# Moving the convolution halo copies and the RMS-norm scaling from the Vector engine to the Scalar engine, with new semaphore counts

A Trainium2 kernel in raw Bass, reviewed for correctness before it was run.

## The reference

~~~python
import numpy as np
import jax
import jax.numpy as jnp
def _softmax(x, axis=-1):
    return jax.nn.softmax(x, axis=axis)
def _gelu(x):
    return jax.nn.gelu(x, approximate=True)
def _silu(x):
    return jax.nn.silu(x)
def _sigmoid(x):
    return jax.nn.sigmoid(x)
def _layernorm(x, axis=-1, eps=1e-05):
    m = jnp.mean(x, axis=axis, keepdims=True)
    v = jnp.var(x, axis=axis, keepdims=True)
    return (x - m) / jnp.sqrt(v + eps)
def _scatter_add(tgt, idx, src, axis=0):
    return tgt.at[idx].add(src)
def _segment_sum(src, seg, n):
    return jax.ops.segment_sum(src, seg, n)
kernel_name = 'mk_prb_d1_jaxref_r4_1b7da6'
def setup_inputs(seed: int=0):
    np.random.seed(seed)
    _w = jnp.asarray
    def _L0_attn_setup():
        import jax, jax.numpy as jnp
        import numpy as np
        from jax import lax
        H = 64
        P = 64
        N = 128
        G = 8
        K = 4
        D_MODEL = 1024
        I = H * P
        GN = G * N
        CONV_DIM = I + 2 * GN
        PROJ = I + CONV_DIM + H
        EPS = 1e-05
        GROUP_SIZE = I // G
        def _reference_tuple_inner(hidden_states, in_proj_w, conv_weight, conv_bias, dt_bias, A_log, D, norm_weight, out_proj_w):
            B, L, _ = hidden_states.shape
            proj = jnp.einsum('bld,pd->blp', hidden_states, in_proj_w)
            gate = proj[..., :I]
            hbc = proj[..., I:I + CONV_DIM]
            dt = proj[..., -H:]
            pad = jnp.pad(hbc, ((0, 0), (K - 1, 0), (0, 0)))
            conv = conv_bias
            for k in range(K):
                conv = conv + pad[:, k:k + L, :] * conv_weight[:, k]
            xBC = jax.nn.silu(conv)
            x = xBC[..., :I].reshape(B, L, H, P)
            Bm = xBC[..., I:I + GN].reshape(B, L, G, N)
            Cm = xBC[..., I + GN:].reshape(B, L, G, N)
            hpg = H // G
            B_h = jnp.repeat(Bm, hpg, axis=2)
            C_h = jnp.repeat(Cm, hpg, axis=2)
            dt_p = jax.nn.softplus(dt + dt_bias)
            A = -jnp.exp(A_log)
            dA = jnp.exp(dt_p * A)
            dtx = dt_p[..., None] * x
            def step(state, inp):
                dA_t, dtx_t, B_t, C_t = inp
                state = state * dA_t[..., None, None] + dtx_t[..., None] * B_t[:, :, None, :]
                y_t = jnp.einsum('bhpn,bhn->bhp', state, C_t)
                return (state, y_t)
            xs = (jnp.moveaxis(dA, 1, 0), jnp.moveaxis(dtx, 1, 0), jnp.moveaxis(B_h, 1, 0), jnp.moveaxis(C_h, 1, 0))
            state0 = jnp.zeros((B, H, P, N), jnp.float32)
            final_state, ys = lax.scan(step, state0, xs)
            y = jnp.moveaxis(ys, 0, 1) + x * D[None, None, :, None]
            y = y.reshape(B, L, I)
            yg = y.reshape(B, L, G, GROUP_SIZE)
            var = jnp.mean(yg * yg, axis=-1, keepdims=True)
            yn = (yg * lax.rsqrt(var + EPS)).reshape(B, L, I) * norm_weight
            yn = yn * jax.nn.silu(gate)
            out = jnp.einsum('bli,di->bld', yn, out_proj_w)
            conv_state_new = jnp.moveaxis(hbc[:, L - (K - 1):, :], 1, 2)
            return (out, conv_state_new, final_state)
        key = jax.random.key(seed)
        ks = jax.random.split(key, 6)
        B, L = (2, 512)
        s = 0.02
        return {'hidden_states': jax.random.normal(ks[0], (B, L, D_MODEL), jnp.float32), 'in_proj_w': jax.random.normal(ks[1], (PROJ, D_MODEL), jnp.float32) * s, 'conv_weight': jax.random.normal(ks[2], (CONV_DIM, K), jnp.float32) * s, 'conv_bias': jnp.zeros((CONV_DIM,), jnp.float32), 'dt_bias': jnp.ones((H,), jnp.float32), 'A_log': jnp.log(jnp.arange(1, H + 1, dtype=jnp.float32)), 'D': jnp.ones((H,), jnp.float32), 'norm_weight': jnp.ones((I,), jnp.float32), 'out_proj_w': jax.random.normal(ks[3], (D_MODEL, I), jnp.float32) * s}
    _L0_attn_in = _L0_attn_setup()
    def _L0_ffn_setup():
        import jax, jax.numpy as jnp
        import numpy as np
        NUM_EXPERTS = 8
        TOP_K = 2
        RANK = 16
        LORA_ALPHA = 32
        SCALING = LORA_ALPHA / RANK
        key = jax.random.key(seed)
        ks = jax.random.split(key, 6)
        B, S, D_IN, D_OUT = (4, 512, 1024, 1024)
        x = jax.random.normal(ks[0], (B, S, D_IN), dtype=jnp.float32)
        W_base = jax.random.normal(ks[1], (D_OUT, D_IN), dtype=jnp.float32) * 0.02
        b_base = jax.random.normal(ks[2], (D_OUT,), dtype=jnp.float32) * 0.02
        W_router = jax.random.normal(ks[3], (NUM_EXPERTS, D_IN), dtype=jnp.float32) * 0.02
        A = jax.random.normal(ks[4], (NUM_EXPERTS, RANK, D_IN), dtype=jnp.float32) * 0.02
        Bm = jax.random.normal(ks[5], (D_OUT, RANK), dtype=jnp.float32) * 0.02
        Bm = jnp.broadcast_to(Bm, (NUM_EXPERTS, D_OUT, RANK)) * jnp.arange(1, NUM_EXPERTS + 1, dtype=jnp.float32)[:, None, None] * 0.2
        return {'x': x, 'W_base': W_base, 'b_base': b_base, 'W_router': W_router, 'A': A, 'B': Bm}
    _L0_ffn_in = _L0_ffn_setup()
    _d = {'L0_attn_hidden_states': _L0_attn_in['hidden_states'], 'L0_attn_in_proj_w': _L0_attn_in['in_proj_w'], 'L0_attn_conv_weight': _L0_attn_in['conv_weight'], 'L0_attn_conv_bias': _L0_attn_in['conv_bias'], 'L0_attn_dt_bias': _L0_attn_in['dt_bias'], 'L0_attn_A_log': _L0_attn_in['A_log'], 'L0_attn_D': _L0_attn_in['D'], 'L0_attn_norm_weight': _L0_attn_in['norm_weight'], 'L0_attn_out_proj_w': _L0_attn_in['out_proj_w'], 'L0_ffn_W_base': _L0_ffn_in['W_base'], 'L0_ffn_b_base': _L0_ffn_in['b_base'], 'L0_ffn_W_router': _L0_ffn_in['W_router'], 'L0_ffn_A': _L0_ffn_in['A'], 'L0_ffn_B': _L0_ffn_in['B']}
    _x0 = _d['L0_attn_hidden_states']
    _d['L0_attn_hidden_states'] = jax.random.normal(jax.random.fold_in(jax.random.key(seed), 1), (1, 2048, 1024), dtype=_x0.dtype)
    del _x0
    return _d
def reference(L0_attn_hidden_states, L0_attn_in_proj_w, L0_attn_conv_weight, L0_attn_conv_bias, L0_attn_dt_bias, L0_attn_A_log, L0_attn_D, L0_attn_norm_weight, L0_attn_out_proj_w, L0_ffn_W_base, L0_ffn_b_base, L0_ffn_W_router, L0_ffn_A, L0_ffn_B):
    def _L0_attn_ref(hidden_states, in_proj_w, conv_weight, conv_bias, dt_bias, A_log, D, norm_weight, out_proj_w):
        import jax, jax.numpy as jnp
        import numpy as np
        from jax import lax
        H = 64
        P = 64
        N = 128
        G = 8
        K = 4
        D_MODEL = 1024
        I = H * P
        GN = G * N
        CONV_DIM = I + 2 * GN
        PROJ = I + CONV_DIM + H
        EPS = 1e-05
        GROUP_SIZE = I // G
        def _reference_tuple_inner(hidden_states, in_proj_w, conv_weight, conv_bias, dt_bias, A_log, D, norm_weight, out_proj_w):
            B, L, _ = hidden_states.shape
            proj = jnp.einsum('bld,pd->blp', hidden_states, in_proj_w)
            gate = proj[..., :I]
            hbc = proj[..., I:I + CONV_DIM]
            dt = proj[..., -H:]
            pad = jnp.pad(hbc, ((0, 0), (K - 1, 0), (0, 0)))
            conv = conv_bias
            for k in range(K):
                conv = conv + pad[:, k:k + L, :] * conv_weight[:, k]
            xBC = jax.nn.silu(conv)
            x = xBC[..., :I].reshape(B, L, H, P)
            Bm = xBC[..., I:I + GN].reshape(B, L, G, N)
            Cm = xBC[..., I + GN:].reshape(B, L, G, N)
            hpg = H // G
            B_h = jnp.repeat(Bm, hpg, axis=2)
            C_h = jnp.repeat(Cm, hpg, axis=2)
            dt_p = jax.nn.softplus(dt + dt_bias)
            A = -jnp.exp(A_log)
            dA = jnp.exp(dt_p * A)
            dtx = dt_p[..., None] * x
            def step(state, inp):
                dA_t, dtx_t, B_t, C_t = inp
                state = state * dA_t[..., None, None] + dtx_t[..., None] * B_t[:, :, None, :]
                y_t = jnp.einsum('bhpn,bhn->bhp', state, C_t)
                return (state, y_t)
            xs = (jnp.moveaxis(dA, 1, 0), jnp.moveaxis(dtx, 1, 0), jnp.moveaxis(B_h, 1, 0), jnp.moveaxis(C_h, 1, 0))
            state0 = jnp.zeros((B, H, P, N), jnp.float32)
            final_state, ys = lax.scan(step, state0, xs)
            y = jnp.moveaxis(ys, 0, 1) + x * D[None, None, :, None]
            y = y.reshape(B, L, I)
            yg = y.reshape(B, L, G, GROUP_SIZE)
            var = jnp.mean(yg * yg, axis=-1, keepdims=True)
            yn = (yg * lax.rsqrt(var + EPS)).reshape(B, L, I) * norm_weight
            yn = yn * jax.nn.silu(gate)
            out = jnp.einsum('bli,di->bld', yn, out_proj_w)
            conv_state_new = jnp.moveaxis(hbc[:, L - (K - 1):, :], 1, 2)
            return (out, conv_state_new, final_state)
        return _reference_tuple_inner(hidden_states, in_proj_w, conv_weight, conv_bias, dt_bias, A_log, D, norm_weight, out_proj_w)[0]
    def _L0_ffn_ref(x, W_base, b_base, W_router, A, B):
        import jax, jax.numpy as jnp
        import numpy as np
        NUM_EXPERTS = 8
        TOP_K = 2
        RANK = 16
        LORA_ALPHA = 32
        SCALING = LORA_ALPHA / RANK
        bs, seq, d_in = x.shape
        T = bs * seq
        xf = x.reshape(T, d_in)
        base = xf @ W_base.T + b_base
        logits = xf @ W_router.T
        rw, sel = jax.lax.top_k(logits, TOP_K)
        rw = jax.nn.softmax(rw, axis=-1)
        onehot = jax.nn.one_hot(sel, NUM_EXPERTS, dtype=rw.dtype)
        w = jnp.einsum('tk,tke->te', rw, onehot)
        h = jnp.einsum('td,erd->ter', xf, A)
        lora = jnp.einsum('ter,te,eor->to', h, w, B) * SCALING
        return (base + lora).reshape(bs, seq, -1)
    x = L0_attn_hidden_states
    xn = _layernorm(x, axis=-1)
    x = x + _L0_attn_ref(xn, L0_attn_in_proj_w, L0_attn_conv_weight, L0_attn_conv_bias, L0_attn_dt_bias, L0_attn_A_log, L0_attn_D, L0_attn_norm_weight, L0_attn_out_proj_w) + _L0_ffn_ref(xn, L0_ffn_W_base, L0_ffn_b_base, L0_ffn_W_router, L0_ffn_A, L0_ffn_B)
    return x
_drawn_inputs = setup_inputs
def setup_inputs(seed=0):
    import zlib
    import numpy as np
    out = dict(_drawn_inputs(seed))
    spreads = {'L0_attn_conv_bias': (0.0, 0.1),
     'L0_attn_dt_bias': (1.0, 0.6),
     'L0_attn_D': (1.0, 0.2),
     'L0_attn_norm_weight': (1.0, 0.2)}
    factors = {'L0_attn_A_log': 8.0, 'L0_ffn_b_base': 3.958}
    for name, (base, spread) in spreads.items():
        noise = np.random.default_rng([zlib.crc32(name.encode()), seed]).standard_normal(out[name].shape)
        drawn = base * np.exp(spread * noise) if base else spread * noise
        out[name] = jnp.asarray(drawn.astype(out[name].dtype))
    for name, factor in factors.items():
        out[name] = (out[name] * factor).astype(out[name].dtype)
    return out
~~~

## The kernel before

This version passed the check below.

Parts that the change does not touch are left out, as marked.

~~~python
import concourse.bass as bass
from concourse import mybir
from contextlib import ExitStack
F32 = mybir.dt.float32
F32R = mybir.dt.float32r
U32 = mybir.dt.uint32
ALU = mybir.AluOpType
ACT = mybir.ActivationFunctionType
L, DM, H, P, N, G = 2048, 1024, 64, 64, 128, 8
I = H * P
HPG = H // G
GC = I // G
TB = 512
NQ = L // TB
Q = 128
NC = TB // Q
KD = DM // 128
XT = GC // 128
NSET = XT + 2
KZ = GC // 128
OT = DM // 128
NE, RANK = 8, 16
EPS = 1e-5
LOG_ZERO = -104.0
NCONST = NSET * 4 + NSET + XT
BIAS0, NORM0 = 4 * NSET, 5 * NSET
PER_G = 14
SLOTS = 1 + NSET + 10 + 6 * PER_G + 17 + 4
K_DT, K_FIRST = 0, 1
K_X = 11
K_OUT = 7
K_TAIL = 20
def k_gate(g_is_0, j):
    return (7 if g_is_0 else 3) + j
NO_GROUP = -1
N_MADE = 16
ACT_EV = 1 + NSET + G * XT + (G - 1) * NSET
DVE_EV = (G - 1) * OT + (1 + OT) + OT
PREPS = G + 1
S_STEPS = NC + 2
LN_STEPS = 4
CR_DENSE, CR_EVAC, CR_2, CR_Y = 4, 2, 2, 4
def layer_kernel(nc, x_tok, x_tr, w_slots, group_const, dt_bias, a_log, d_skip, b_base, lora_b, out_tr):
    ctx = ExitStack()
    with ctx:
        def sb(name, shape, dt=F32):
            return ctx.enter_context(nc.sbuf_tensor(name, shape, dt))
        def pb(name):
            return ctx.enter_context(nc.psum_tensor(name, [128, 512], F32))
        def sem(name):
            return ctx.enter_context(nc.semaphore(name))
# ... lines 52 to 57 left out
        BC = [sb(f"BC{i}", [128, 2, TB]) for i in range(2)]
        BT, CT = ([bc[:, i, :] for bc in BC] for i in range(2))
# ... lines 60 to 74 left out
        E = sb("E", [128, HPG, Q])
# ... lines 76 to 120 left out
        DT = H + NE
# ... lines 122 to 126 left out
        cum_dram = nc.dram_tensor("cum_scratch", [NC, H, Q], F32).ap()
        w_split = nc.dram_tensor("w_split", [2 * SLOTS, 128, 1024], F32).ap()
# ... lines 129 to 229 left out
        DT_ACT, DT_DVE, RT_DVE = 7, 19, 19
# ... lines 231 to 457 left out
        def _(act):
# ... lines 459 to 461 left out
            def split_hi(s, h):
                nc.scalar.activation(w_hl[s][:, h, 0, :], w_raw[s][:, 512 * h:512 * h + 512], ACT.Copy).then_inc(hi_done, 1)
            def ln_high(b, i, banks=ln_banks):
                for h in range(2):
# ... lines 466 to 487 left out
            def block_body(q, first_block, last_block):
# ... lines 489 to 500 left out
                            act.wait_ge(dense_done, dense_n(0, g, k, h))
                            act.wait_ge(w_stored[s][h], n * 16)
                            split_hi(s, h)
                def ev_conv(g, k, j, b, p):
                    r = j % 2
                    act.wait_ge(dense_done, dense_n(q, g if k >= K_X else 0, k, 1))
                    if j >= 2:
                        act.wait_ge(post, post_n(q, g + 1, j - 2))
                    elif k >= K_X:
                        act.wait_ge(gate_done, grp(q, g) * XT + (j + 2 + 1))
                    if j == 0:
                        act.wait_ge(consts_ready, q * PREPS + g + 2)
                    nc.scalar.activation(conv_in[r][:, 3:3 + TB], bank[b][:], ACT.Copy)
                    nc.scalar.activation(conv_u[r], bank[b][:], ACT.Identity, bias=const_g[p][:, BIAS0 + j:BIAS0 + j + 1],
                                         scale=const_g[p][:, 4 * j + 3:4 * j + 4]).then_inc(evac_act, 1)
                def tanh_conv(g, j):
                    act.wait_ge(taps, (post_n(q, g + 1, j)) * 4)
                    nc.scalar.activation(conv_in[j % 2][:, 0:TB], conv_u[j % 2], ACT.Tanh).then_inc(tanh_done, 1)
                def ev_gate(g, first, j, p):
                    k = k_gate(first, j)
                    b = (k if first else k - 4) % 2
                    act.wait_ge(dense_done, dense_n(q, g, k, 1))
                    if j < 2:
                        act.wait_ge(post, post_n(q, g, 4 + j))
                    else:
                        act.wait_ge(gate_done, grp(q, g) * XT + (j - 2 + 1))
                    if j == 0:
                        act.wait_ge(consts_ready, q * PREPS + g + 2)
                    nc.scalar.activation(conv_in[j % 2][:, 0:TB], bank[b][:], ACT.Tanh, scale=0.5)
                    nc.scalar.activation(conv_u[j % 2], bank[b][:], ACT.Copy,
                                         scale=const_g[p][:, NORM0 + j:NORM0 + j + 1]).then_inc(evac_act, 1)
                def load_cum(g, c):
                    act.dma_start(cum_b[c % 2][:], cum_dram[c, bass.ds(g * HPG, HPG), :].unsqueeze(0)
                                  .broadcast_to([128, HPG, Q])).then_inc(cumb_loaded[c % 2], 16)
                def chunk_1(g, p, c, last=False):
                    n = chunk(q, g, c)
                    act.wait_ge(xd_done, n + 1)
                    act.wait_ge(s1, n * 2 + 1)
                    nc.scalar.activation(x_ck[:], pX[:], ACT.Copy).then_inc(ck_evac, 1)
                    act.wait_ge(s1, n * 2 + 2)
                    nc.scalar.activation(B_hi[:], pCB[:, 0:N], ACT.Copy).then_inc(ck_evac, 1)
                    if not (first_block and c == 0):
                        nc.scalar.activation(C_hi[:], CT[p][:, c * Q:(c + 1) * Q], ACT.Copy)
                    if c == 0:
                        act.wait_ge(prep_done, q * PREPS + g + 2)
                    act.wait_ge(cumb_loaded[c % 2], (q * (2 * G) + g * 2 + (c // 2 + 1)) * 16)
                    for h in range(HPG):
                        ins = nc.scalar.activation(E[:, h, :], cum_b[c % 2][:, h, :], ACT.Relu, scale=-1.0,
                                                   bias=tok_g[:, 4 * NC + c, h:h + 1])
                        if h % 4 == 3:
                            ins.then_inc(relu_done, 1)
                    if not (first_block and c == 0):
                        act.wait_ge(s_upd, grp(q, g) * S_STEPS + (c + 1 + 1))
                        nc.scalar.activation(S_hi[:], S_cur[:], ACT.Copy).then_inc(cs_hi, 1)
                    for h in range(2):
                        act.wait_ge(relu_done, n * 2 + (h + 1))
                        nc.scalar.activation(E_flat[:, 512 * h:512 * h + 512], E_flat[:, 512 * h:512 * h + 512], ACT.Exp,
                                             scale=-1.0).then_inc(exp_done, 1)
                    if not (last_block and c == NC - 1):
                        act.wait_ge(xw_done, n * 2 + 2)
                        nc.scalar.activation(wx_hi[:], wx[:], ACT.Copy).then_inc(wx_hi_done, 1)
                    if c < 2:
                        load_cum(g, c + 2)
                    elif not last:
                        load_cum(g + 1, c - 2)
                def mean_square(g, c):
                    n = chunk(q, g, c)
                    act.wait_ge(y_step, n * 3 + (3 + CR_Y))
                    nc.scalar.activation(xD[:], y[:], ACT.Square, scale=float(GC) ** -0.5,
                                         accum_out=ssq[:]).then_inc(sq_done, 1)
                def z_high(g, c):
                    act.wait_ge(z_done, chunk(q, g, c) * 2 + (1 + 4))
                    nc.scalar.activation(z_hi[:, :, c * Q:(c + 1) * Q], z_t[:], ACT.Copy).then_inc(zhi_done, 1)
                split(0, K_DT)
                act.wait_ge(dense_done, dense_n(q, 0, K_DT, 1))
                nc.scalar.activation(dtT, bank[0][0:DT, :], ACT.Copy).then_inc(evac_act, 1)
                def first_unit(j):
                    split(0, K_FIRST + j)
                    if j >= 1:
                        tanh_conv(-1, j - 1)
                    ev_conv(-1, K_FIRST + j, j, (1 + j) % 2, 1)
                first_unit(0)
                act.wait_ge(dt_dve, q * DT_DVE + 1)
# ... lines 584 to 616 left out
                def router_copy():
                    act.wait_ge(wT_done, q + 1)
                    nc.scalar.activation(w_tok[:], pU[:], ACT.Copy).then_inc(w_tok_ready, 1)
                def group(g, p, first=False, last=False):
                    def gate_unit(j):
                        split(g, k_gate(first, j))
                        ev_gate(g, first, j, p)
                    def x_unit(j, z=None):
                        split(g, K_X + j)
                        if z is not None:
                            z_high(g, z)
                        if not last:
                            if j >= 1:
                                tanh_conv(g, j - 1)
                            ev_conv(g, K_X + j, j, (K_X + j) % 2, p)
                    def out_unit(m):
                        if not first:
                            split(g, K_OUT + m)
                    gate_unit(0)
                    gate_unit(1)
                    chunk_1(g, p, 0, last)
                    split(g, k_gate(first, 2))
                    if not first:
                        z_high(g - 1, 3)
                    ev_gate(g, first, 2, p)
                    gate_unit(3)
                    out_unit(0)
                    if first:
                        router_exp()
                    mean_square(g, 0)
                    chunk_1(g, p, 1, last)
                    out_unit(1)
# ... lines 649 to 666 left out
                        x_unit(j, 1 if j == x[1] else None)
                    mean_square(g, 2)
                    chunk_1(g, p, 3, last)
                    for j in range(x[2], x[3]):
                        x_unit(j)
                    if x[3] == x[4]:
                        z_high(g, 2)
                    for j in range(x[3], x[4]):
                        x_unit(j, 2 if j == x[3] else None)
                    mean_square(g, 3)
                    if last:
                        x_unit(7)
                        z_high(7, 3)
                        x_unit(8)
                    else:
                        tanh_conv(g, 5)
                group(0, 0, first=True)
                if first_block:
                    for g in range(1, G - 1):
                        group(g, g % 2)
                else:
                    with act.Fori(0, 3) as pair:
                        group(pair * 2 + 1, 1)
                        group(pair * 2 + 2, 0)
                group(7, 1, last=True)
                def store(m):
                    act.wait_ge(evac_dve, tail_n(q, 2 * m + 1))
                    act.dma_start(out_tr[bass.ds(q, 1), :, 2 * m:2 * m + 2, :].rearrange("b p o t -> (b p) o t"),
                                  acc[:, 2 * m:2 * m + 2, :]).then_inc(out_stored, 16)
# ... lines 696 to 713 left out
        def _(pe):
            pe.sem_inc(dense_done, CR_DENSE)
            pe.wait_ge(const_made, N_MADE)
            def ln_transpose(b, i, src=xn_next, banks=ln_banks):
                if src is xn_first and i < 2:
                    pe.wait_ge(xn_act_done, i + 1)
                elif src is xn_first:
                    pe.wait_ge(xn_done, 2 * (i - 1) + CR_2)
                else:
                    pe.wait_ge(xn_done, b * NC + (i + 1 + CR_2))
                for h in range(2):
                    if 2 * i + h >= len(banks):
# ... lines 726 to 732 left out
            def block_body(q, first_block, last_block):
# ... lines 734 to 741 left out
                def three(out, lhs, rhs, start, stop):
                    nc.tensor.matmul(out, lhs[0], rhs[0], start=start, stop=False)
                    nc.tensor.matmul(out, lhs[0], rhs[1], start=False, stop=False)
                    return nc.tensor.matmul(out, lhs[1], rhs[0], start=False, stop=stop)
                def in_unit(g, k, b, more=None):
                    for h in range(2):
                        weights(g, k, h)
# ... lines 749 to 766 left out
                def ffn_unit(j):
                    pe.wait_ge(evac_dve, out_n(q, 7, 6 + j) if j < 2 else ffn_n(q, j - 2))
                    more = None
                    if j >= 1:
                        def more():
                            pe.wait_ge(evac_dve, ffn_n(q, 0))
                            return nc.tensor.matmul(bank[(K_X + j) % 2][:], lora_sb[:, (j - 1) * 128:j * 128], w_tok[:],
                                                    start=False, stop=True)
                    in_unit(7, K_X + j, (K_X + j) % 2, more)
                def out_units(g, m, tail=False):
                    k = (K_TAIL if tail else K_OUT) + m
                    for h in range(2):
                        i = 2 * m + h
                        if i >= 2:
                            pe.wait_ge(evac_dve, tail_n(q, i - 2) if tail else out_n(q, g, i - 2))
                        elif tail:
                            pe.wait_ge(evac_dve, ffn_n(q, 7 + i))
                        else:
                            pe.wait_ge(evac_act, act_n(q, g, 2 + i))
                        if i == 0:
                            pe.wait_ge(z_done, chunk(q, g if tail else g - 1, 3) * 2 + (2 + 4))
                        weights(g, k, h)
                        b = ((K_TAIL if tail else 3) + i) % 2
# ... lines 790 to 792 left out
                def chunk_1(g, c, p):
                    n = chunk(q, g, c)
                    cs = slice(c * Q, (c + 1) * Q)
                    if c == 0:
                        pe.wait_ge(post, post_n(q, g, NSET - 1))
                    for j in range(XT):
                        mm = nc.tensor.transpose(pX[:, j * 128:(j + 1) * 128], xT[p][:, j, cs], ident[:])
# ... lines 800 to 802 left out
                def chunk_2(g, c, p):
                    n = chunk(q, g, c)
                    carried = not (first_block and c == 0)
                    if carried:
                        pe.wait_ge(cs_lo, carry_n(q, g, c, first_block))
                        pe.wait_ge(y_step, n * 3 - 2 + CR_Y)
                        three(pS[:], (C_hi[:], C_lo[:]), (S_hi[:], S_lo[:]), True, True).then_inc(s2, 1)
                    pe.wait_ge(y_step, n * 3 + (0 + CR_Y))
                    pe.wait_ge(xw_done, n * 2 + 1)
                    for h in range(HPG):
# ... lines 813 to 818 left out
                def chunk_2b(g, c, after_router=False):
                    n = chunk(q, g, c)
                    if last_block and c == NC - 1:
                        return
                    pe.wait_ge(bl_done, n + 1)
                    pe.wait_ge(wx_lo_done, upd_n(q, g, c, last_block))
                    pe.wait_ge(s_upd, grp(q, g) * S_STEPS + (c + 1 + (0 if first_block and c == 0 else 1)))
                    if after_router:
                        pe.wait_ge(w_tok_ready, q + 1)
                    three(pU[:], (B_hi[:], B_lo[:]), (wx_hi[:], wx_lo[:]), True, True).then_inc(st_done, 1)
                def chunk_3(g, c):
                    n = chunk(q, g, c)
                    pe.wait_ge(z_done, n * 2 + (4 - 1))
                    pe.wait_ge(yn_done, n + 1)
                    for j in range(XT):
                        mm = nc.tensor.transpose(pD0[:, j * 128:(j + 1) * 128], yn[c % 2][:, j * 128:(j + 1) * 128], ident[:])
                    mm.then_inc(s3, 1)
                def dt_slot(first_tile, end_tile):
                    pe.wait_ge(xn_lo_done, q * (2 * NC) + 2 * end_tile)
                    cols = slice(first_tile * 128, end_tile * 128)
                    for t in range(KD):
                        if t % 4 == 0:
                            weights(0, K_DT, t // 4)
                        mm = three(bank[0][0:DT, cols], w(K_DT, t, DT), (xn_hi[:, t, cols], xn_lo[:, t, cols]),
                                   t == 0, t == KD - 1)
                    return mm
                pe.wait_ge(evac_dve, q * DVE_EV + (-1 + CR_EVAC))
                if first_block:
                    dt_slot(0, NC // 2)
# ... lines 848 to 850 left out
                for j in range(NSET):
                    if j == 0:
                        pe.wait_ge(evac_dve, q * DVE_EV + (0 + CR_EVAC))
                    elif j == 1:
                        pe.wait_ge(evac_act, q * ACT_EV + (1 + CR_EVAC))
                    else:
                        pe.wait_ge(evac_act, act_n(q, -1, 4 + j - 2))
                    in_unit(0, K_FIRST + j, (1 + j) % 2)
                    if j == 0:
                        pe.wait_ge(evac_act, q * ACT_EV + (1 + CR_EVAC))
                        for i in range(NC):
                            mm = nc.tensor.matmul(pD0[:, i * DT:(i + 1) * DT], dtT[:, i * 128:(i + 1) * 128],
# ... lines 863 to 875 left out
                def router_transpose():
                    pe.wait_ge(rt_dve, q * RT_DVE + RT_DVE)
                    pe.wait_ge(s_upd, grp(q, G - 1) * S_STEPS + (1 + 1 + 1))
                    for i in range(NC):
                        mm = nc.tensor.transpose(pU[:, i * 128:(i + 1) * 128], w_tok[:, i * 128:(i + 1) * 128], ident[:])
# ... lines 881 to 943 left out
                    ln_transpose(q + 1, 2)
                out_units(7, 1, tail=True)
                if not last_block:
                    ln_transpose(q + 1, 3)
                out_units(7, 2, tail=True)
                out_units(7, 3, tail=True)
            block_body(0, True, False)
            with pe.Fori(1, NQ - 1) as q:
                block_body(q, False, False)
            block_body(NQ - 1, False, True)
        @block.vector
        def _(dve):
            for s, n in ((evac_dve, CR_EVAC), (xn_done, CR_2), (y_step, CR_Y), (z_done, 4), (s_upd, 1)):
                dve.sem_inc(s, n)
            def lo_second_half(s, n):
                dve.wait_ge(hi_done, n)
                nc.vector.tensor_tensor(w_hl[s][:, 1, 1, :], w_raw[s][:, 512:1024], w_hl[s][:, 1, 0, :].bitcast(F32),
                                        ALU.subtract).then_inc(lo1_done, 1)
            def ln_stats(b, i, src=x_next):
                dve.wait_ge(x_loaded[i], (b + 1) * 16)
                for h in range(2):
                    nc.vector.bn_stats(stats[:, i, h, :], src[i][:, 512 * h:512 * h + 512]).then_inc(ln_stat, 1)
                dve.wait_ge(ln_stat, (b * NC + i) * LN_STEPS + 2)
                nc.vector.tensor_tensor(ln_sync[:, i:i + 1], stats[:, i, 0, 1:2], stats[:, i, 1, 1:2], ALU.add)\
                    .then_inc(ln_stat, 1)
                nc.vector.bn_aggr(mv[:, i, :], stats[:, i, :, :].rearrange("p a b -> p (a b)")).then_inc(ln_stat, 1)
            def ln_apply(b, i):
# ... lines 971 to 973 left out
                nc.vector.tensor_scalar(xn_next[i], x_next[i], mv[:, i, 0:1], ln_r[:, i, 1:2],
                                        ALU.subtract, ALU.mult).then_inc(xn_done, 1)
            def ln_low(b, i, banks=ln_banks):
                for h in range(2):
# ... lines 978 to 985 left out
            def ln_apply_first(i):
                dve.wait_ge(ln_rstd, i * 2 + 2)
                nc.vector.tensor_scalar(xn_first[i], x_first[i], mv[:, i, 0:1], ln_r[:, i, 1:2],
                                        ALU.subtract, ALU.mult).then_inc(xn_done, 2)
            ln_apply_first(2)
            ln_apply_first(3)
            for i in range(NC):
                ln_low(0, i, ln_banks_first)
            dve.wait_ge(const_loaded, 96)
            nc.vector.tensor_scalar(consts[:], consts[:], 0.5, None, ALU.mult).then_inc(const_vec, 1)
            dve.wait_ge(const_act, 1)
            nc.vector.tensor_scalar(A_neg[:], A_neg[:], -1.0, None, ALU.mult).then_inc(const_vec, 1)
            dve.wait_ge(const_made, N_MADE)
            dve.wait_ge(const_vec, 2)
# ... lines 1000 to 1004 left out
            def block_body(q, first_block, last_block):
# ... lines 1006 to 1010 left out
                    if wait:
                        dve.wait_ge(dt_dve, q * DT_DVE + n_dt)
                def rt_step(ins, wait=True):
                    nonlocal n_rt
                    n_rt += 1
                    ins.then_inc(rt_dve, 1)
                    if wait:
                        dve.wait_ge(rt_dve, q * RT_DVE + n_rt)
                def lo(g, k):
                    if first_block:
                        lo_second_half(k % 2, g * (2 * PER_G) + (2 * (k + 2) + 2))
                def conv_taps(g, j, p):
                    r, n = j % 2, (post_n(q, g + 1, j) - 1) * 4
                    if j >= 2:
                        dve.wait_ge(post, post_n(q, g + 1, j - 2))
                    elif g is not NO_GROUP:
                        dve.wait_ge(gate_done, grp(q, g) * XT + (j + 2 + 1))
                    if j == 0:
                        dve.wait_ge(consts_ready, q * PREPS + (1 if g is NO_GROUP else g + 2))
                    nc.vector.tensor_copy(conv_in[r][:, 0:3], halo_in[:, j, :]).then_inc(taps, 1)
                    dve.wait_ge(evac_act, act_n(q, g, 4 + j))
                    nc.vector.tensor_copy(halo_out[:, j, :], conv_in[r][:, TB:TB + 3])
                    for t in range(3):
                        dve.wait_ge(taps, n + t + 1)
                        nc.vector.scalar_tensor_tensor(out=conv_u[r], in0=conv_in[r][:, t:t + TB],
                                                       scalar=const_g[p][:, 4 * j + t:4 * j + t + 1], in1=conv_u[r],
                                                       op0=ALU.mult, op1=ALU.add).then_inc(taps, 1)
                def silu(g, j, p):
                    dve.wait_ge(tanh_done, post_n(q, g + 1, j))
                    dst = xT[p][:, j, :] if j < XT else (BT, CT)[j - XT][p]
                    nc.vector.scalar_tensor_tensor(out=dst, in0=conv_in[j % 2][:, 0:TB], scalar=1.0, in1=conv_u[j % 2],
                                                   op0=ALU.add, op1=ALU.mult).then_inc(post, 1)
                def gate_tile(g, j, first):
                    if j == 0 and not first:
                        dve.wait_ge(z_done, chunk(q, g - 1, 3) * 2 + (1 + 4))
                    dve.wait_ge(evac_act, act_n(q, g, j))
                    nc.vector.scalar_tensor_tensor(out=gate[:, j, :], in0=conv_in[j % 2][:, 0:TB], scalar=1.0,
                                                   in1=conv_u[j % 2], op0=ALU.add, op1=ALU.mult).then_inc(gate_done, 1)
                def chunk_1(g, c):
                    n = chunk(q, g, c)
                    updates = not (last_block and c == NC - 1)
                    if c == 0:
                        dve.wait_ge(prep_done, q * PREPS + g + 2)
                    dve.wait_ge(ck_evac, n * 2 + 1)
                    nc.vector.tensor_tensor(heads(dtx[:]), heads(pX[:]), per_head(0, c), ALU.mult)\
# ... lines 1056 to 1058 left out
                    dve.wait_ge(ck_evac, n * 2 + 2)
                    nc.vector.tensor_tensor(CBm, pCB[:, N:N + Q], causal[:], ALU.mult).then_inc(cbm_done, 1)
                    nc.vector.tensor_tensor(B_lo[:], pCB[:, 0:N], B_hi[:].bitcast(F32), ALU.subtract).then_inc(bl_done, 1)
                    dve.wait_ge(cbm_done, n + 1)
                def masked(g, c):
                    n = chunk(q, g, c)
                    for h in range(2):
                        dve.wait_ge(exp_done, n * 2 + (h + 1))
                        nc.vector.tensor_tensor(E[:, 4 * h:4 * h + 4, :], E[:, 4 * h:4 * h + 4, :],
                                                CBm.unsqueeze(1).broadcast_to([128, 4, Q]), ALU.mult).then_inc(m_done, 1)
                def chunk_2(g, c):
                    n = chunk(q, g, c)
                    if first_block and c == 0:
                        dve.wait_ge(s2, n * 2 + 2)
                        dve.wait_ge(xd_done, n + 1 + 1)
                        nc.vector.tensor_tensor(y[:], pY[:], xD[:], ALU.add).then_inc(y_step, 3)
                        return
                    dve.wait_ge(s2, n * 2 + 1)
                    nc.vector.tensor_tensor(heads(y[:]), heads(pS[:]), per_head(2, c), ALU.mult).then_inc(y_step, 1)
                    dve.wait_ge(s2, n * 2 + 2)
                    dve.wait_ge(y_step, n * 3 + (1 + CR_Y))
                    nc.vector.tensor_tensor(y[:], y[:], pY[:], ALU.add).then_inc(y_step, 1)
                    dve.wait_ge(xd_done, n + 1 + 1)
                    dve.wait_ge(y_step, n * 3 + (2 + CR_Y))
                    nc.vector.tensor_tensor(y[:], y[:], xD[:], ALU.add).then_inc(y_step, 1)
                def normalize(g, c):
                    n = chunk(q, g, c)
                    dve.wait_ge(rstd_done, n * 2 + 2)
                    nc.vector.tensor_scalar(yn[c % 2][:], y[:], rstd[:, 1:2], None, ALU.mult).then_inc(yn_done, 1)
                def state(g, c):
                    if last_block and c == NC - 1:
                        return
                    dve.wait_ge(st_done, upd_n(q, g, c, last_block))
                    if first_block and c == 0:
                        dve.wait_ge(s_upd, grp(q, g) * S_STEPS + 1)
                        nc.vector.tensor_copy(S_cur[:], pU[:]).then_inc(s_upd, 2)
                        return
                    dve.wait_ge(sdec_done, dec_n(q, g, c, first_block, last_block))
                    nc.vector.tensor_tensor(S_cur[:], S_dec[:], pU[:], ALU.add)\
                        .then_inc(s_upd, 3 if last_block and c == NC - 2 else 1)
                def gated(g, c):
                    n = chunk(q, g, c)
                    if c == 0:
                        dve.wait_ge(gate_done, grp(q, g) * XT + XT)
                    dve.wait_ge(s3, n + 1)
                    nc.vector.tensor_tensor(z_t[:], pD0[:].rearrange("p (j t) -> p j t", j=XT),
                                            gate[:, :, c * Q:(c + 1) * Q], ALU.mult).then_inc(z_done, 1)
                def gated_lo(g, c):
                    n = chunk(q, g, c)
                    dve.wait_ge(zhi_done, n + 1)
                    cs = slice(c * Q, (c + 1) * Q)
                    nc.vector.tensor_tensor(z_lo[:, :, cs], z_t[:], z_hi[:, :, cs].bitcast(F32), ALU.subtract)\
                        .then_inc(z_done, 1)
                def out_adds(g, m, tail=False):
                    for h in range(2):
                        i = 2 * m + h
                        dve.wait_ge(dense_done, dense_n(q, g, (K_TAIL if tail else K_OUT) + m, h))
                        n = tail_n(q, i) if tail else out_n(q, g, i)
                        dve.wait_ge(evac_dve, n - 2)
                        b = ((K_TAIL if tail else 3) + i) % 2
                        nc.vector.tensor_tensor(acc[:, i, :], acc[:, i, :], bank[b][:], ALU.add).then_inc(evac_dve, 1)
                def ffn_evac(j):
                    b = (K_X + j) % 2
                    dve.wait_ge(dense_done, dense_n(q, 7, K_X + j, 1))
                    dve.wait_ge(evac_dve, ffn_n(q, j - 2))
                    if j == 0:
                        dve.wait_ge(w_tok_ready, q + 1)
                        nc.vector.tensor_tensor(w_tok[:], w_tok[:], bank[b][:], ALU.mult).then_inc(evac_dve, 1)
                    else:
                        nc.vector.scalar_tensor_tensor(out=acc[:, j - 1, :], in0=bank[b][:], scalar=bb[:, j - 1:j],
                                                       in1=acc[:, j - 1, :], op0=ALU.add, op1=ALU.add).then_inc(evac_dve, 1)
                def consts_next(g, p):
                    nc.vector.tensor_scalar(const_g[1 - p][:], consts[:, bass.ds(g + 2, 1), :].rearrange("p a c -> p (a c)"),
                                            1.0, None, ALU.mult).then_inc(consts_ready, 1)
                def prep(g):
                    nc.vector.tensor_scalar(tok_g[:], tok[:, :, bass.ds(g * HPG, HPG)], 1.0, None, ALU.mult)
# ... lines 1135 to 1137 left out
                    nc.vector.tensor_scalar(halo_in[:].rearrange("p j t -> p (j t)"),
                                            halo[:, bass.ds(g + 1, 1), :, :].rearrange("p a j t -> p (a j t)"),
                                            1.0, None, ALU.mult).then_inc(prep_done, 1)
                    if first_block:
                        return
                    dve.wait_ge(s_upd, grp(q, g) * S_STEPS + 1)
                    nc.vector.tensor_scalar(S_cur[:], S_all[:, bass.ds(g, 1), :].rearrange("p a c -> p (a c)"),
                                            1.0, None, ALU.mult).then_inc(s_upd, 1)
                def save_state(g):
                    if last_block:
                        return
                    dve.wait_ge(s_upd, grp(q, g) * S_STEPS + (5 + 1))
                    nc.vector.tensor_scalar(S_all[:, bass.ds(g, 1), :].rearrange("p a c -> p (a c)"), S_cur[:],
                                            1.0, None, ALU.mult).then_inc(s_upd, 1)
                nc.vector.tensor_copy(const_g[1][:], consts[:, 0, :]).then_inc(consts_ready, 1)
                nc.vector.tensor_copy(const_g[0][:], consts[:, 1, :]).then_inc(consts_ready, 1)
# ... lines 1154 to 1234 left out
                def group(g, p, first=False, last=False):
# ... lines 1236 to 1262 left out
                    if not first:
                        gated_lo(g - 1, 3)
                    gate_tile(g, 2, first)
                    lo(g, k_gate(first, 3))
                    chunk_2(g, 0)
                    gate_tile(g, 3, first)
                    out_unit(0)
                    state(g, 0)
                    if not last:
                        consts_next(g, p)
                    if first:
                        router_top()
                    normalize(g, 0)
                    chunk_1(g, 1)
                    out_unit(1)
                    masked(g, 1)
                    out_unit(2)
                    if first:
                        x_unit(0)
                    chunk_2(g, 1)
                    gated(g, 0)
                    out_unit(3)
                    state(g, 1)
                    if first:
                        x_unit(1)
                    normalize(g, 1)
                    gated_lo(g, 0)
                    chunk_1(g, 2)
                    masked(g, 2)
                    x = [2, 3] if first else [1, 2] if last else [0, 1]
                    if last:
                        x_unit(0)
                    x_unit(x[0])
                    if not first:
                        x_low(x[1])
                    chunk_2(g, 2)
                    gated(g, 1)
                    if first:
                        state(g, 2)
                        x_low(x[1])
                    x_conv(x[1])
                    gated_lo(g, 1)
                    if not first:
                        x_low(x[1] + 1)
                        state(g, 2)
                        x_conv(x[1] + 1)
                    normalize(g, 2)
                    chunk_1(g, 3)
                    masked(g, 3)
                    if last and not last_block:
                        ln_stats(q + 1, 0)
                        ln_stats(q + 1, 1)
                    x = [4, 5] if first or last else [3, 4]
                    x_unit(x[0])
                    if not first:
                        x_low(x[1])
                    if last and not last_block:
                        ln_apply(q + 1, 0)
                        ln_apply(q + 1, 1)
                    chunk_2(g, 3)
                    gated(g, 2)
                    if first:
                        state(g, 3)
                        x_low(x[1])
                    x_conv(x[1])
                    gated_lo(g, 2)
                    if not first:
                        x_low(x[1] + 1)
                        state(g, 3)
                        x_conv(x[1] + 1)
                    normalize(g, 3)
                    save_state(g)
                    if last:
                        x_unit(7)
                        if not last_block:
                            ln_stats(q + 1, 2)
                        gated(7, 3)
                        gated_lo(7, 3)
                        if not last_block:
                            ln_stats(q + 1, 3)
                        x_unit(8)
                    else:
                        silu(g, 5, 1 - p)
# ... lines 1346 to 1416 left out
def kernel(**inputs):
# ... lines 1418 to 1436 left out
    args = [nc.dram_tensor(n, v.shape, mybir.dt.from_np(v.dtype), kind="ExternalInput").ap() for n, v in arrays.items()]
    args.append(nc.dram_tensor("out_tr_dram", (NQ, 128, OT, TB), F32, kind="ExternalOutput").ap())
# ... lines 1439 to 1443 left out
~~~

## The change

The change takes small copies and one full-width multiply off the Vector engine. `ev_conv` on the Scalar engine now fills `conv_in[r][:, 0:3]` from `halo_in` and saves `halo_out` straight from the PSUM bank, so each convolution tile costs three `taps` increments instead of four. `normalize` becomes a Scalar `Copy` with `rstd` as its per-partition scale, placed where that engine already has work between the mean square and the next chunk. `yn_done` gains one starting credit, so that `chunk_2` can wait on it before it overwrites `y`.

~~~diff
--- before.py
+++ after.py
@@ -509,13 +509,16 @@
                     elif k >= K_X:
                         act.wait_ge(gate_done, grp(q, g) * XT + (j + 2 + 1))
                     if j == 0:
                         act.wait_ge(consts_ready, q * PREPS + g + 2)
+                        act.wait_ge(prep_done, q * PREPS + g + 2)
+                    nc.scalar.activation(conv_in[r][:, 0:3], halo_in[:, j, :], ACT.Copy)
                     nc.scalar.activation(conv_in[r][:, 3:3 + TB], bank[b][:], ACT.Copy)
+                    nc.scalar.activation(halo_out[:, j, :], bank[b][:, TB - 3:TB], ACT.Copy)
                     nc.scalar.activation(conv_u[r], bank[b][:], ACT.Identity, bias=const_g[p][:, BIAS0 + j:BIAS0 + j + 1],
                                          scale=const_g[p][:, 4 * j + 3:4 * j + 4]).then_inc(evac_act, 1)
                 def tanh_conv(g, j):
-                    act.wait_ge(taps, (post_n(q, g + 1, j)) * 4)
+                    act.wait_ge(taps, (post_n(q, g + 1, j)) * 3)
                     nc.scalar.activation(conv_in[j % 2][:, 0:TB], conv_u[j % 2], ACT.Tanh).then_inc(tanh_done, 1)
                 def ev_gate(g, first, j, p):
                     k = k_gate(first, j)
                     b = (k if first else k - 4) % 2
@@ -540,8 +543,10 @@
                     act.wait_ge(s1, n * 2 + 2)
                     nc.scalar.activation(B_hi[:], pCB[:, 0:N], ACT.Copy).then_inc(ck_evac, 1)
                     if not (first_block and c == 0):
                         nc.scalar.activation(C_hi[:], CT[p][:, c * Q:(c + 1) * Q], ACT.Copy)
+                    if c >= 1:
+                        normalize(g, c - 1)
                     if c == 0:
                         act.wait_ge(prep_done, q * PREPS + g + 2)
                     act.wait_ge(cumb_loaded[c % 2], (q * (2 * G) + g * 2 + (c // 2 + 1)) * 16)
                     for h in range(HPG):
@@ -567,8 +572,12 @@
                     n = chunk(q, g, c)
                     act.wait_ge(y_step, n * 3 + (3 + CR_Y))
                     nc.scalar.activation(xD[:], y[:], ACT.Square, scale=float(GC) ** -0.5,
                                          accum_out=ssq[:]).then_inc(sq_done, 1)
+                def normalize(g, c):
+                    n = chunk(q, g, c)
+                    act.wait_ge(rstd_done, n * 2 + 2)
+                    nc.scalar.activation(yn[c % 2][:], y[:], ACT.Copy, scale=rstd[:, 1:2]).then_inc(yn_done, 1)
                 def z_high(g, c):
                     act.wait_ge(z_done, chunk(q, g, c) * 2 + (1 + 4))
                     nc.scalar.activation(z_hi[:, :, c * Q:(c + 1) * Q], z_t[:], ACT.Copy).then_inc(zhi_done, 1)
                 split(0, K_DT)
@@ -632,8 +641,10 @@
                     def out_unit(m):
                         if not first:
                             split(g, K_OUT + m)
                     gate_unit(0)
+                    if not first:
+                        normalize(g - 1, 3)
                     gate_unit(1)
                     chunk_1(g, p, 0, last)
                     split(g, k_gate(first, 2))
                     if not first:
@@ -675,8 +686,9 @@
                         x_unit(j, 2 if j == x[3] else None)
                     mean_square(g, 3)
                     if last:
                         x_unit(7)
+                        normalize(7, 3)
                         z_high(7, 3)
                         x_unit(8)
                     else:
                         tanh_conv(g, 5)
@@ -828,9 +840,9 @@
                     three(pU[:], (B_hi[:], B_lo[:]), (wx_hi[:], wx_lo[:]), True, True).then_inc(st_done, 1)
                 def chunk_3(g, c):
                     n = chunk(q, g, c)
                     pe.wait_ge(z_done, n * 2 + (4 - 1))
-                    pe.wait_ge(yn_done, n + 1)
+                    pe.wait_ge(yn_done, n + 1 + 1)
                     for j in range(XT):
                         mm = nc.tensor.transpose(pD0[:, j * 128:(j + 1) * 128], yn[c % 2][:, j * 128:(j + 1) * 128], ident[:])
                     mm.then_inc(s3, 1)
                 def dt_slot(first_tile, end_tile):
@@ -952,9 +964,9 @@
                 block_body(q, False, False)
             block_body(NQ - 1, False, True)
         @block.vector
         def _(dve):
-            for s, n in ((evac_dve, CR_EVAC), (xn_done, CR_2), (y_step, CR_Y), (z_done, 4), (s_upd, 1)):
+            for s, n in ((evac_dve, CR_EVAC), (xn_done, CR_2), (y_step, CR_Y), (z_done, 4), (yn_done, 1), (s_upd, 1)):
                 dve.sem_inc(s, n)
             def lo_second_half(s, n):
                 dve.wait_ge(hi_done, n)
                 nc.vector.tensor_tensor(w_hl[s][:, 1, 1, :], w_raw[s][:, 512:1024], w_hl[s][:, 1, 0, :].bitcast(F32),
@@ -1019,20 +1031,15 @@
                 def lo(g, k):
                     if first_block:
                         lo_second_half(k % 2, g * (2 * PER_G) + (2 * (k + 2) + 2))
                 def conv_taps(g, j, p):
-                    r, n = j % 2, (post_n(q, g + 1, j) - 1) * 4
-                    if j >= 2:
-                        dve.wait_ge(post, post_n(q, g + 1, j - 2))
-                    elif g is not NO_GROUP:
-                        dve.wait_ge(gate_done, grp(q, g) * XT + (j + 2 + 1))
+                    r, n = j % 2, (post_n(q, g + 1, j) - 1) * 3
                     if j == 0:
                         dve.wait_ge(consts_ready, q * PREPS + (1 if g is NO_GROUP else g + 2))
-                    nc.vector.tensor_copy(conv_in[r][:, 0:3], halo_in[:, j, :]).then_inc(taps, 1)
                     dve.wait_ge(evac_act, act_n(q, g, 4 + j))
-                    nc.vector.tensor_copy(halo_out[:, j, :], conv_in[r][:, TB:TB + 3])
                     for t in range(3):
-                        dve.wait_ge(taps, n + t + 1)
+                        if t:
+                            dve.wait_ge(taps, n + t)
                         nc.vector.scalar_tensor_tensor(out=conv_u[r], in0=conv_in[r][:, t:t + TB],
                                                        scalar=const_g[p][:, 4 * j + t:4 * j + t + 1], in1=conv_u[r],
                                                        op0=ALU.mult, op1=ALU.add).then_inc(taps, 1)
                 def silu(g, j, p):
@@ -1067,8 +1074,9 @@
                         nc.vector.tensor_tensor(E[:, 4 * h:4 * h + 4, :], E[:, 4 * h:4 * h + 4, :],
                                                 CBm.unsqueeze(1).broadcast_to([128, 4, Q]), ALU.mult).then_inc(m_done, 1)
                 def chunk_2(g, c):
                     n = chunk(q, g, c)
+                    dve.wait_ge(yn_done, n + 1)
                     if first_block and c == 0:
                         dve.wait_ge(s2, n * 2 + 2)
                         dve.wait_ge(xd_done, n + 1 + 1)
                         nc.vector.tensor_tensor(y[:], pY[:], xD[:], ALU.add).then_inc(y_step, 3)
@@ -1080,12 +1088,8 @@
                     nc.vector.tensor_tensor(y[:], y[:], pY[:], ALU.add).then_inc(y_step, 1)
                     dve.wait_ge(xd_done, n + 1 + 1)
                     dve.wait_ge(y_step, n * 3 + (2 + CR_Y))
                     nc.vector.tensor_tensor(y[:], y[:], xD[:], ALU.add).then_inc(y_step, 1)
-                def normalize(g, c):
-                    n = chunk(q, g, c)
-                    dve.wait_ge(rstd_done, n * 2 + 2)
-                    nc.vector.tensor_scalar(yn[c % 2][:], y[:], rstd[:, 1:2], None, ALU.mult).then_inc(yn_done, 1)
                 def state(g, c):
                     if last_block and c == NC - 1:
                         return
                     dve.wait_ge(st_done, upd_n(q, g, c, last_block))
@@ -1271,9 +1275,8 @@
                     if not last:
                         consts_next(g, p)
                     if first:
                         router_top()
-                    normalize(g, 0)
                     chunk_1(g, 1)
                     out_unit(1)
                     masked(g, 1)
                     out_unit(2)
@@ -1284,9 +1287,8 @@
                     out_unit(3)
                     state(g, 1)
                     if first:
                         x_unit(1)
-                    normalize(g, 1)
                     gated_lo(g, 0)
                     chunk_1(g, 2)
                     masked(g, 2)
                     x = [2, 3] if first else [1, 2] if last else [0, 1]
@@ -1305,9 +1307,8 @@
                     if not first:
                         x_low(x[1] + 1)
                         state(g, 2)
                         x_conv(x[1] + 1)
-                    normalize(g, 2)
                     chunk_1(g, 3)
                     masked(g, 3)
                     if last and not last_block:
                         ln_stats(q + 1, 0)
@@ -1329,9 +1330,8 @@
                     if not first:
                         x_low(x[1] + 1)
                         state(g, 3)
                         x_conv(x[1] + 1)
-                    normalize(g, 3)
                     save_state(g)
                     if last:
                         x_unit(7)
                         if not last_block:
~~~

## The check

The check is the build for the chip, then a run in the instruction-level simulator with its race detector on. The run must end, and the outputs must be finite and agree with the reference within bounds. The ways it can end:

A. it passes
B. a data race: two accesses to the same memory (SBUF, PSUM or DRAM) that nothing orders, a PSUM bank conflict among them
C. a semaphore race: a wait that different increments can meet, or an increment or clear that is not ordered with a wait and can change what the wait sees
D. deadlock or hang: instructions wait on each other for ever, whether the build finds the cycle, the simulator stops, or the run times out
E. NaN or inf turns up in an output or on the way
F. wrong values: finite, but they differ from the reference by more than the check allows
G. a read of memory that was never written or still holds another tile's data, or an access out of bounds
H. the build refuses the kernel: no space, an operand or instruction that the hardware rules do not allow, or a check of the builder such as low-precision accumulation
I. the chip stops the program with an error

## The review, before the run

**`taps`.** Each tile now makes three increments, with base `(post_n - 1) * 3`. Taps 1 and 2 wait for `n + 1` and `n + 2`, and `tanh_conv` waits for `post_n * 3`. For the first tile that is base 0, waits 1 and 2, then 3. Tap 0 needs no `taps` wait, because both its inputs come from Scalar before `evac_act`, and `dve.wait_ge(evac_act, act_n(q, g, 4 + j))` remains.

**`conv_in[r][:, 0:3]`.** Scalar already waits for `post` of tile j-2, or for `gate_done` of gate tile j+2, before it writes columns 3 onward. The new write sits behind the same waits, so dropping the Vector copies of them loses nothing.

**`halo_in`.**
- `prep(g)` fills it for the convolution issued as `ev_conv(g, ...)`. Scalar waits `prep_done >= q*9 + g + 2` at j = 0, and later j follow in program order.
- For g = -1 the value is `q*9 + 1`. This needs one increment at the block start, in lines not shown. `PREPS = G + 1` and the existing wait for 2 in group 0 imply it.
- `prep(g+1)` overwrites the buffer only after Vector has waited `evac_act` for j = 5, which follows Scalar's last read.

**`halo_out`.** The `evac_act` increment on `conv_u` follows its write, and Vector waits for it before the next `prep`. The next Scalar write waits for that `prep`. `bank[:, TB-3:TB]` equals the old `conv_in[:, TB:TB+3]`.

**`yn_done` values.** With the credit, the count after chunk n is n + 2, and `chunk_3` waits `n + 1 + 1`. `chunk_2(n)` waits n + 1, meaning chunk n-1 has been scaled; chunk 0 passes on the credit. Normalizations per block number 24 (c = 0..2), 7 at the start of groups 1–7, and 1 in the last group: 32, as before. The credit comes from Vector and the rest from Scalar. Scalar's first increment follows a `y_step` wait behind that credit, so the order is fixed.

**`y`, `rstd`, `ssq`.** `chunk_2` now waits at its top, before any write of `y`. Scalar runs `normalize(n)` before `mean_square(n+1)`, so the next `sq_done` cannot let `rstd` be rewritten early. Scalar has waited `rstd_done`, so it cannot overwrite `ssq` early.

**`yn[c % 2]` reuse.** Scalar has no direct wait on `s3`, so the transitive path matters. `chunk_3(n-2)` raises `s3`, and Vector's `gated(n-2)` waits for it. `gated(n-2)` precedes `chunk_2(n)` in Vector order, including across groups. Then `y_step` leads to `mean_square(n)` and `normalize(n)`. It is ordered.

**Deadlock.** The new Vector wait adds no cycle: `masked(g, c)` needs exponentials that Scalar issues after the same normalization. The risk is TensorE order.
- In `chunk_1(g, c)`, Scalar takes `s1` of chunk c before it normalizes c-1. TensorE must not put `chunk_3(g, c-1)` ahead of its `chunk_1(g, c)`. Vector runs `gated(c-1)` after `chunk_2(c)`, which agrees with the safe order.
- `gate_unit(0)` waits for gate projection 0 before `normalize(g-1, 3)`, so that projection must precede `chunk_3(g-1, 3)`.
- In the first block, `x_unit(7)` likewise waits for FFN unit 7 before `normalize(7, 3)`. Vector's `x_unit(7)` then `gated(7, 3)` points to the safe order.

**Operands and numerics.** `ACT.Copy` with a pointer scale is already used in `ev_gate`. Shapes match, and the arithmetic is the same single multiply.

**Least trusted.** The place deserving least trust is `normalize(g - 1, 3)` after `gate_unit(0)`, because the TensorE group order is not shown.

A 82%, B 5%, C 2%, D 8%, E 0.5%, F 1.5%, G 0.5%, H 0.4%, I 0.1%.

Forecast: A

## The result

The version failed with a data race.

~~~text
PsumBankConflict: PSUM bank conflict (core 0): PE WRITE(pU) and the earlier DVE READ(pU) both use PSUM bank 5, partitions 0-31, and nothing orders them: the earlier instruction is DVE instruction #887 and engine PE is only synchronized with DVE instructions through #886. Two engines may not access one 2048-byte PSUM bank within the same 32-partition quadrant at the same time, reads included and whether or not their bytes overlap (here partitions 0-127 on DVE and 0-127 on PE): the bank is one single-ported RAM per partition and the hardware does not arbitrate. On trn2 the NEFF runs to completion and NRT reports TRAINIUM_NC_ERROR_TYPE_PSUM_COLLISION (NRT_EXEC_COMPLETED_WITH_ERR, code 1004), a colliding read can return corrupted data and a colliding Activation or DVE write is mostly dropped; measured for every pairing of a PE write, an Activation read or write and a DVE read or write in one block, clean across quadrants and across banks. Order the two with a semaphore wait, or put them on different banks. (neuron-cc's scheduler fences such pairs, in a pass concourse does not run; Tile serializes the accesses to each PSUM bank.)
Prior Instruction I-20400 : DVE TensorTensor wait:S[sdec_done]>=24 out=[dt.float32@S_cur_set:[[512, 128], [1, 512]]] in=[dt.float32@S_dec_set:[[512, 128], [1, 512]], dt.float32@pU_set:[[512, 128], [1, 512]]] op=AluOpType.add  update:S[s_upd]++1
Current Instruction I-12106 :  PE Matmult wait:S[xn_done]>=8 out=[dt.float32@pU_set:[[512, 128], [1, 128]]] in=[dt.float32@ident_set:[[128, 128], [1, 128]], dt.float32@xT0_set+1024:[[2048, 128], [1, 128]]] start_tensor_calc=True stop_tensor_calc=True is_transpose=True tile_size=(128, 128) tile_position=(0, 0) 
~~~

## The repair

A later version passed the same check. Against the failing version:

~~~diff
--- before.py
+++ after.py
@@ -943,18 +943,19 @@
                 if first_block:
                     for g in range(1, G - 1):
                         group(g, g % 2)
                 else:
                     with pe.Fori(0, 3) as pair:
                         group(pair * 2 + 1, 1)
                         group(pair * 2 + 2, 0)
                 group(7, 1, last=True)
                 if not last_block:
+                    pe.wait_ge(s_upd, grp(q, 7) * S_STEPS + 6)
                     ln_transpose(q + 1, 0)
                     ln_transpose(q + 1, 1)
                 out_units(7, 0, tail=True)
                 if not last_block:
                     ln_transpose(q + 1, 2)
                 out_units(7, 1, tail=True)
                 if not last_block:
                     ln_transpose(q + 1, 3)
                 out_units(7, 2, tail=True)
@@ -1099,18 +1100,19 @@
                         return
                     dve.wait_ge(sdec_done, dec_n(q, g, c, first_block, last_block))
                     nc.vector.tensor_tensor(S_cur[:], S_dec[:], pU[:], ALU.add)\
                         .then_inc(s_upd, 3 if last_block and c == NC - 2 else 1)
                 def gated(g, c):
                     n = chunk(q, g, c)
                     if c == 0:
                         dve.wait_ge(gate_done, grp(q, g) * XT + XT)
                     dve.wait_ge(s3, n + 1)
+                    dve.wait_ge(z_done, n * 2 + 4)
                     nc.vector.tensor_tensor(z_t[:], pD0[:].rearrange("p (j t) -> p j t", j=XT),
                                             gate[:, :, c * Q:(c + 1) * Q], ALU.mult).then_inc(z_done, 1)
                 def gated_lo(g, c):
                     n = chunk(q, g, c)
                     dve.wait_ge(zhi_done, n + 1)
                     cs = slice(c * Q, (c + 1) * Q)
                     nc.vector.tensor_tensor(z_lo[:, :, cs], z_t[:], z_hi[:, :, cs].bitcast(F32), ALU.subtract)\
                         .then_inc(z_done, 1)
                 def out_adds(g, m, tail=False):
~~~

## Which parts matter

Each of these was run through the same check:

- only the part of the repair at lines 952 to 952 (from `ln_transpose(q + 1, 0)`) of the failing version: failed with a data race ("RaceCondition: Single-core race (core 0) / WRITE(z_t) without proper synchronization with prior op READ(z_t) which is DVE instruction #3272, but this WRITE is only synchronized with DVE instructions through #3271. / Prior Instruction I-23812 : DVE TensorTensor wait:S[zhi_done]>=127 out=[dt.float32r@z_lo_set+256:[[2048, 128], [512, 4], [1, 128]]] in=[dt.float32@z_t_set:[[512, 128], [1, 512]], dt.float32@z_hi_set+256:[[2048, 128], [512, 4], [1, 128]]] op=AluOpType.subtract  update:S[z_done]++1")
- only the part of the repair at lines 1108 to 1108 (from `nc.vector.tensor_tensor(z_t[:], pD0[:].rearrange("p (j t) -> p j t", j`) of the failing version: failed with a data race, as before

## Why

The fault is a lost ordering. In the version before, `normalize` ran on the Vector engine, and its `yn_done` increment covered more than `yn`. In the last group the Vector order was `chunk_2(g, 3)`, `gated(g, 2)`, `gated_lo(g, 2)`, `state(g, 3)`, `normalize(g, 3)`. TensorE's `chunk_3(7, 3)` waited for that `yn_done`, so everything TensorE did afterwards was ordered behind `state(7, 3)`, which reads `pU`.

The change moves the increment to the Scalar engine. Its chain is now `chunk_2(7, 3)` → `y_step` → `mean_square` → `rstd_done` → `normalize(7, 3)` → `yn_done`. That chain leaves Vector at `chunk_2`, before `state(7, 3)`. The count is still right, but it proves less.

The message fits.
- The TensorE instruction waits `xn_done >= 8`. `b * NC + (i + 1 + CR_2)` gives 8 only for b = 1, i = 1, so it is `ln_transpose(q + 1, 1)` in block 0.
- Its wait is met by `ln_apply(q + 1, 1)`, which Vector runs before `chunk_2(7, 3)`.
- The Vector instruction waits `sdec_done >= 24`. Block 0 has three such `state` calls per group, because c = 0 returns early. Eight groups make 24, hence `state(7, 3)`.
- Every earlier `state` is covered, because the next `chunk_2b`, and `router_transpose` too, waits on `s_upd` before it writes `pU`. Only the last one has no such successor.

The repair's first line, `pe.wait_ge(s_upd, grp(q, 7) * S_STEPS + 6)`, restores the edge directly. In block 0 a group adds 2+1+1+1 in `state` and 1 in `save_state`, on a starting credit of 1. After `state(7, 3)` the count is 6 above `grp * S_STEPS`. With `grp` = 7 in block 0 that is 48. This cures the conflict: TensorE now waits for the completion of the reader.

The second line, `dve.wait_ge(z_done, n * 2 + 4)`, mends a second loss of the same kind, on `z_t`. `gated(7, 3)` overwrites `z_t`, which `gated_lo(7, 2)` reads. Before, the path was `gated_lo(7, 2)` → Vector `normalize(7, 3)` → `yn_done` → `chunk_3` → `s3` → `gated(7, 3)`. Now `yn_done` no longer covers that read, and the `z_done` wait of `chunk_3`, `n * 2 + 3`, is met by `gated` of the chunk before and not by its `gated_lo`. Four credits and two increments per chunk make `n * 2 + 4` the value after that `gated_lo`.

The partial run names `zhi_done >= 127`, so n = 126: q = 3, g = 7, c = 2, in the last block. There two calls that would order the pair do not act: `save_state`, whose `s_upd` wait is met by `state(7, 3)`, and `ln_stats(q + 1, 2)`, with its own `ln_stat` wait.

The runs of parts decide. The first line alone removes the `pU` conflict and exposes the `z_t` race. The second line alone leaves the `pU` conflict as before. Both together pass, so both are needed. Neither repair line touches the halo copies, the `taps` counts or the `yn_done` credit, and neither message names them. The change without the `normalize` move was not run.

The bodies of `x_low` and `x_conv` and TensorE's order in the last group are left out, so which instruction is Vector #886, and how TensorE's own `evac_dve` waits stand to it, is not settled.

## On a chip

The `pU` conflict would do harm on a chip if the two accesses overlap: the Trainium skill's PSUM page states that a TensorE write and a VectorE read in one bank and quadrant raise a collision error and mostly corrupt the read, which here feeds `S_cur`. No run shows that they overlap in time. For `z_t` both accesses are on the Vector engine with other work between them, and nothing shown measures harm from that write after read.

## The review in hindsight

The step that went wrong is the `yn_done` paragraph: "With the credit, the count after chunk n is n + 2, and `chunk_3` waits `n + 1 + 1`." It showed that the values match and took that as the same ordering. It never asked what else Vector's old increment had published. The buffer checks for this move covered `y`, `rstd` and `yn`, the operands of the moved instruction, and `ssq`, but not `pU` or `z_t`, which Vector had finished reading before the old `normalize(g, 3)`.

The diff gave the hint, because the deleted `normalize(g, 3)` stands after `state(g, 3)` and `gated_lo(g, 2)`. The `z_t` half can mostly be followed in printed lines: `gated` at c = 3 waits only on `s3`, `chunk_3` waits `z_done` at `n * 2 + (4 - 1)`, one short of the value after `gated_lo`, and the last block skips the work of `save_state` and `ln_stats`. The `pU` half was harder, since the first `ln_transpose` calls and the contents of `ln_banks` were left out.

The least trust went to a TensorE ordering deadlock, and B was given 5%.

## What to carry to other kernels

When an instruction that raises a semaphore moves to another engine, matching counts are not enough: the old increment may also have told its waiters that earlier work on the old engine was done. List the reads and writes that stood before it in the old engine's order, and for each buffer used again find the wait that still covers it. Include reuse on the same engine, and look first at the last group and last block, where the next trip's waits are missing.
